# A change to a kernel

A Trainium2 kernel in raw Bass. Each change is traced through the code before it is run; then its result is given, and at the end why.

## The inputs

The reference program's inputs, by name, type and shape:

~~~text
x: float32 [32, 128, 256]
ctx_1024: float32 [32, 128, 256]
L0_ffn_Wr: float32 [256, 8]
L0_ffn_rb: float32 [8]
L0_ffn_W1: float32 [8, 256, 512]
L0_ffn_W2: float32 [8, 512, 256]
L0_ffn_W3: float32 [8, 256, 512]
L0_ffn_Ws1: float32 [256, 512]
L0_ffn_Ws2: float32 [512, 256]
L0_ffn_Ws3: float32 [256, 512]
L1_xattn_w_cq: float32 [256]
L1_xattn_b_cq: float32 []
L1_xattn_w_c: float32 [256]
L1_xattn_b_c: float32 []
L1_xattn_w_q: float32 [256]
L1_xattn_b_q: float32 []
L1_xattn_W_l: float32 [256, 1024]
L1_xattn_b_l: float32 [256]
L1_ffn_W_exp: float32 [256, 1024]
L1_ffn_b_exp: float32 [1024]
L1_ffn_up_weights: float32 [10, 512, 2, 2]
L1_ffn_up_bias: float32 [1024]
L1_ffn_down_weights: float32 [10, 512, 2, 2]
L1_ffn_W_con: float32 [1024, 256]
L1_ffn_b_con: float32 [256]
L1_ffn_down_bias: float32 [256]
~~~

## The kernel

This version passes the check below. Parts that the changes do not touch are left out, as marked.

~~~python
import concourse.bass as bass
from concourse import mybir
from contextlib import ExitStack
F32 = mybir.dt.float32
F16 = mybir.dt.float16
BF16 = mybir.dt.bfloat16
I32 = mybir.dt.int32
ALU = mybir.AluOpType
ACT = mybir.ActivationFunctionType
AX = mybir.AxisListType
MASK_AT, GATE_AT, SLOTS_AT, ROUTED_AT = 16, 22, 42, 48
P = 128
D = 256
C = D // P
EPS = 1e-5
HI, LO = 0, 1
PARTS = ((HI, HI), (HI, LO), (LO, HI))
PS = 4096.0
XS = 64.0
# ... lines 20 to 38 left out
def build_program(nc, x, ctx_in, Wr, rb, W1, W2, W3, Ws1, Ws2, Ws3, w_cq, b_cq, w_c, b_c, w_q, b_q,
                  WlT, b_l, WexpT, b_exp, up_w, up_bias, dn_w, W_con, b_con, dn_bias, out):
    NB = x.shape[0]
    E = W1.shape[0]
# ... lines 43 to 49 left out
    TOPK = 2
    NT = NB * TOPK + E
    NE = (NB * TOPK * P + E * (P - 1)) // P
# ... lines 53 to 55 left out
    sem = lambda name: ctx.enter_context(nc.semaphore(name))
    sems = lambda name, n: [sem(f"{name}{i}") for i in range(n)]
    per = lambda name, shape, dt=F32: ctx.enter_context(nc.sbuf_tensor(name, shape, dt))
# ... lines 59 to 67 left out
    with ctx:
        ident = per("ident", [P, P])
        mhalf = per("mhalf", [P, 1])
        epsc = per("epsc", [P, 1])
        spare = per("spare", [1, 3, 32])
        ones = per("ones", [P, P])
        logits = per("logits", [P, NB, E])
        gate = per("gate", [P, TOPK, NB])
        slot = per("slot", [P, TOPK, NB], I32)
        tile_expert = per("tile_expert", [1, NT], I32)
        wm = per("wm", [P, 3, E, 2, C * H], F16)
        first = per("first", [P, 2, D])
        shared = ctx.enter_context(ExitStack())
        per = lambda name, shape, dt=F32, scope=shared: scope.enter_context(nc.sbuf_tensor(name, shape, dt))
        stage = per("stage", [P, 4, C * H])
# ... lines 83 to 88 stand in the diff
            if eng is nc.vector:
                eng.memset(spare[:, 0, turn[0]:turn[0] + 1], 0.0)
            elif eng is nc.scalar:
                eng.copy(spare[:, 2, turn[0]:turn[0] + 1], ones[0:1, 0:1])
            else:
                eng.tensor_tensor(out=spare[:, 1, turn[0]:turn[0] + 1], in0=ones[0:1, 0:1], in1=ones[0:1, 0:1], op=ALU.mult)
# ... lines 95 to 99 left out
        s_first = sem("s_first")
        with ExitStack() as ph:
            sb = lambda name, shape, dt=F32: ph.enter_context(nc.sbuf_tensor(name, shape, dt))
            ps_ = lambda name, shape, dt=F32: ph.enter_context(nc.psum_tensor(name, shape, dt))
# ... lines 104 to 108 left out
            qs = sb("qs", [P, 2, NH, 4, DH], F16)
            ks = sb("ks", [P, 2, NH, 4, DH], F16)
            qT = sb("qT1", [P, 2, HH, P], F16)
            kT = sb("kT1", [P, 2, HH, P], F16)
            nmx = sb("nmx", [P, 2, 2, P // 2], BF16)
            mT = sb("mT", [P, 2, P], BF16)
            pT = sb("pT", [P, 2, 2, HP2, P])
# ... lines 116 to 124 stand in the diff
            st2 = sb("st2", [P, 4, 6])
            mv2 = sb("mv2", [P, 4, 2])
# ... lines 127 to 133 stand in the diff
            selb = sb("selb", [P, HP2, P], BF16)
            S = ps_("S", [P, 2, HP2, P])
# ... lines 136 to 141 left out
            s_wr, s_k0, s_kf = sem("s_wr"), sem("s_k0"), sem("s_kf")
            s_lx = sems("s_lx", NX)
            s_mv1, s_rs1, s_xn, s_qh, s_ql = (sem(n) for n in ("s_mv1", "s_rs1", "s_xn", "s_qh", "s_ql"))
            s_kv = sem("s_kv")
            s_tq, s_tk, s_eq, s_ek = (sem(n) for n in ("s_tq", "s_tk", "s_eq", "s_ek"))
# ... lines 147 to 152 left out
            s_x1st, s_h1st, s_h1Tst = sems("s_x1st", 2), sems("s_h1st", 2), sems("s_h1Tst", 2)
            CONSTS = 11
            heads = lambda a: a.rearrange("p (h d) -> p h d", h=NH)
            with nc.Block() as block:
                @block.sync
                def _(sp):
# ... lines 159 to 178 left out
                    for t in range(NB + 1):
                        load(t + 6)
                        if t == 6:
                            for j in range(2):
                                sp.wait_ge(s_x1st[j], 16)
                                sp.wait_ge(s_h1Tst[j], 16)
# ... lines 185 to 187 left out
                        if t < NB:
                            fill(t)
                            sp.wait_ge(s_x1, t + 1)
                            sp.dma_start(x1_d[t, :, :], x1[:, t % 2, :]).then_inc(s_x1st[t % 2], 16)
                        if t >= 1:
                            sp.wait_ge(s_h1, t)
                            sp.dma_start(h1_d[t - 1, :, :], h1[:, (t - 1) % 2, :]).then_inc(s_h1st[(t - 1) % 2], 16)
                            sp.wait_ge(s_h1l, t)
                            sp.dma_start(h1T_d[t - 1, :, :], hr[:, (t - 1) % 2, :, :, :]).then_inc(s_h1Tst[(t - 1) % 2], 16)
# ... lines 197 to 206 stand in the diff
                    G.memset(mhalf[:, :], -0.5).then_inc(s_c, 1)
                    G.memset(epsc[:, :], EPS).then_inc(s_c, 1)
                    G.memset(ones[:, :], 1.0).then_inc(s_c, 1)
                    G.memset(ident[:, :], 1.0).then_inc(s_k0, 1)
                    pool.wait_ge(s_k0, 1)
                    G.affine_select(out=ident[:, :], in_=ident[:, :], compare_op=ALU.is_equal, fill=0.0,
                                    base=0, pattern=[[-1, P]], channel_multiplier=1).then_inc(s_k0, 1)
                    def selectors():
                        for g in range(2):
                            rows = slice(g * P // 2, (g + 1) * P // 2)
                            pool.wait_ge(s_kf, 1)
                            pool.wait_ge(s_rs1, 4)
                            pool.wait_ge(s_k0, 2 + g)
                            G.affine_select(out=self_[rows, :, :], in_=self_[rows, :, :], compare_op=ALU.is_equal,
                                            fill=0.0, base=0, pattern=[[-1, HP2], [0, P]],
                                            channel_multiplier=1).then_inc(s_k0, 1)
                    pool.wait_ge(s_c, CONSTS)
                    def rstd(t, s_mv, s_rs, mv, rs):
                        if 0 <= t < NB:
                            k = t % 4
                            pool.wait_ge(s_mv, 2 * t + 2)
                            G.tensor_tensor(out=rs[:, k, 0:1], in0=mv[:, k, 1:2], in1=epsc[:, :], op=ALU.add).then_inc(s_rs, 1)
                            pool.wait_ge(s_rs, 2 * t + 1)
                            G.tensor_tensor(out=rs[:, k, 1:2], in0=rs[:, k, 0:1], in1=mhalf[:, :],
                                            op=ALU.pow).then_inc(s_rs, 1)
                    one = ones[:, 0:1].unsqueeze(1).broadcast_to([P, NH, DH])
                    one2 = ones[:, 0:1].unsqueeze(1).unsqueeze(1).broadcast_to([P, NH, 2, DH])
# ... lines 234 to 246 stand in the diff
                                            op=ALU.mult).then_inc(s_kv, 1)
                            pool.wait_ge(s_kv, 3 * t + 1)
                            G.tensor_tensor(out=ks[:, t % 2, :, 1, :], in0=heads(cb[:, t % NC, :]),
                                            in1=ks[:, t % 2, :, 0, :], op=ALU.subtract).then_inc(s_kv, 1)
                    def query_rest(t):
                        if 0 <= t < NB:
                            pool.wait_ge(s_qh, t + 1)
                            G.tensor_tensor(out=qs[:, t % 2, :, 2, :], in0=heads(xn[:, t % 2, :]),
                                            in1=qs[:, t % 2, :, 0, :], op=ALU.subtract).then_inc(s_ql, 1)
                    for t in range(-4, NB + 1):
                        rstd(t - 1, s_mv2, s_rs2, mv2, rs2)
# ... lines 258 to 264 stand in the diff
                            selectors()
                            pool.wait_ge(s_k0, 4)
# ... lines 267 to 273 stand in the diff
                    V.memset(va[:, :, :, DH + 1:2 * DH], 0.0).then_inc(s_c, 1)
                    V.memset(nmx[:, :, :, :], 0.0).then_inc(s_c, 1)
                    V.memset(zeros[:, :, :], 0.0).then_inc(s_c, 1)
                    dve.wait_ge(s_k0, 2)
                    V.tensor_copy(identh[:, :], ident[:, :]).then_inc(s_c, 1)
                    V.tensor_copy(identb[:, :], ident[:, :]).then_inc(s_c, 1)
                    def stats(t, src, st, mv, s_mv):
                        k = t % 4
                        V.bn_stats(st[:, k, :], src).then_inc(s_mv, 1)
                        dve.wait_ge(s_mv, 2 * t + 1)
                        V.bn_aggr(mv[:, k, :], st[:, k, :]).then_inc(s_mv, 1)
                    def input_stats(t):
                        if 0 <= t < NB:
                            dve.wait_ge(s_lx[t % NX], 32 * (t // NX + 1))
                            if t >= 4:
                                dve.wait_ge(s_xn, t - 3)
                            stats(t, xb[:, t % NX, :], st1, mv1, s_mv1)
# ... lines 291 to 313 left out
                    def attended(t):
                        if 0 <= t < NB:
# ... lines 316 to 323 left out
                            V.tensor_tensor(x1[:, t % 2, :], x1[:, t % 2, :], xb[:, t % NX, :], ALU.add).then_inc(s_x1, 1)
                            dve.wait_ge(s_x1, t + 1)
                            stats(t, x1[:, t % 2, :], st2, mv2, s_mv2)
                    def router(t):
                        if 0 <= t < NB:
                            dve.wait_ge(s_lg, t + 1)
                            V.tensor_scalar(logits[:, t, :], Ml, 1.0 / (16.0 * XS * WS), None, ALU.mult).then_inc(s_lc1, 1)
                    def second_rest(t):
                        if 0 <= t < NB:
                            dve.wait_ge(s_h1e, t + 1)
                            V.scalar_tensor_tensor(hr[:, t % 2, LO, :, :], Mv, XS, hr[:, t % 2, HI, :, :], ALU.mult,
                                                   ALU.subtract).then_inc(s_h1l, 1)
                    def router_weights():
                        dve.wait_ge(s_wr, 17)
                        V.scalar_tensor_tensor(wrp[:, LO, :, :], wr[:, :, :], WS, wrp[:, HI, :, :], ALU.mult,
                                               ALU.subtract).then_inc(s_wr, 1)
# ... lines 340 to 347 stand in the diff
                            selector()
# ... lines 349 to 354 left out
                        input_stats(t + 5)
# ... lines 356 to 362 left out
                def _(act):
                    A = nc.scalar
# ... lines 365 to 382 left out
                    def shift(t, h):
                        if 0 <= t < NB:
# ... lines 385 to 387 left out
                            A.copy(mT[:, h, :], TM).then_inc(s_em[h], 1)
                    def turned_values(t):
                        if 0 <= t < NB:
                            act.wait_ge(s_pv, 2 * t + 2)
                            A.copy(oT[:, :, :], O[:, :, :]).then_inc(s_oe, 1)
                    def second_rows(t):
                        if 0 <= t < NB:
                            act.wait_ge(s_h1t, t + 1)
                            if t >= 2:
                                act.wait_ge(s_h1Tst[t % 2], 16 * (t // 2))
                                act.wait_ge(s_lg, t - 1)
                            A.mul(hr[:, t % 2, HI, :, :], Mv, XS).then_inc(s_h1e, 1)
                    def query_high(t):
                        if 0 <= t < NB:
                            act.wait_ge(s_xn, t + 1)
                            if t >= 2:
# ... lines 404 to 409 stand in the diff
                            act.wait_ge(s_wr, 16)
                            A.mul(wrp[:, HI, :, :], wr[:, :, :], WS).then_inc(s_wr, 1)
# ... lines 412 to 427 left out
                def _(pe):
# ... lines 429 to 450 left out
                    def scores(t, h):
                        if 0 <= t < NB:
# ... lines 453 to 456 left out
                            for j in range(HP2):
                                for g in range(2):
                                    rows = slice(g * P // 2, (g + 1) * P // 2)
# ... lines 460 to 475 left out
                    def scores_turned(t, h):
                        if 0 <= t < NB:
# ... lines 478 to 482 left out
                            for j in range(HP2):
                                for g in range(2):
                                    rows = slice(g * P // 2, (g + 1) * P // 2)
                                    MM(ST[:, g, j, :], kT[rows, t % 2, HP2 * h + j, :], qT[rows, t % 2, HP2 * h + j, :],
                                       start=True, stop=False)
                                for g in range(2):
                                    rows = slice(g * P // 2, (g + 1) * P // 2)
# ... lines 490 to 547 left out
        with ExitStack() as ph:
# ... lines 549 to 585 left out
            s_xh3, s_fh, s_fl, s_wh, s_wl = (sem(n) for n in ("s_xh3", "s_fh", "s_fl", "s_wh", "s_wl"))
            s_ast, s_scat = sems("s_ast", 2), sems("s_scat", 4)
            NP = NB // 2
            onp = stage_on(NP)
# ... lines 590 to 595 left out
            with nc.Block() as block:
                @block.sync
                def _(sp):
# ... lines 599 to 604 left out
                    sp.dma_start(rbb[:, :], rb.rearrange("(o e) -> o e", o=1).broadcast_to([P, E])).then_inc(s_rb, 16)
                    for t in range(-4, NP + 1):
                        for n in split(t + 2):
                            weight(n)
# ... lines 609 to 614 stand in the diff
                        if t == NP - 1:
                            for k in range(4):
                                sp.wait_ge(s_scat[k], 64 * (NP // 4))
                            for i in range(2):
                                sp.dma_start(first[:, i, :], xs_d[i * P:(i + 1) * P, :]).then_inc(s_first, 16)
                        if 0 <= t < NP:
                            sp.wait_ge(s_ad, 2 * t + 2)
                            sp.dma_start(pairs(acc_d, t), ao[:, t % 2, :, :]).then_inc(s_ast[t % 2], 16)
                        if 0 <= t + 3 < NP:
# ... lines 624 to 632 stand in the diff
                        if t < NP:
                            pe.wait_ge(*loaded(t))
                            rows = hq if t == 0 else hp[:, t % 4, :, :, :, :]
# ... lines 636 to 690 left out
                def _(dve):
# ... lines 692 to 696 left out
                    TT, TS, RED = nc.vector.tensor_tensor, nc.vector.tensor_scalar, nc.vector.tensor_reduce
# ... lines 698 to 760 left out
                    def mul(t, h):
                        if t < NP:
                            dve.wait_ge(s_sl, 2 * t + h + 1)
                            if t >= 1:
                                dve.wait_ge(s_fh, 2 * t - 1 + h)
                                dve.wait_ge(s_fl, 2 * t - 1 + h)
                            nc.vector.scalar_tensor_tensor(hf[:, h, :, :], U[h][:, :, :], ES / (XS * WS),
                                                           sg[:, h, :, :], ALU.mult, ALU.mult).then_inc(s_ml, 1)
# ... lines 769 to 773 left out
                    def add(t, j):
                        if t >= 0:
# ... lines 776 to 778 left out
                            rows = xr[:, t % 4, :, :] if t else xq
# ... lines 780 to 830 left out
        per = lambda name, shape, dt=F32: ctx.enter_context(nc.sbuf_tensor(name, shape, dt))
# ... lines 832 to 849 left out
        with ExitStack() as ph:
# ... lines 851 to 875 left out
            s_yst = sems("s_yst", 2)
# ... lines 877 to 883 left out
            with nc.Block() as block:
                @block.sync
                def _(sp):
                    as_col = lambda a: a.rearrange("(c p) -> p c", p=P)
                    as_rows = lambda a, n: a.rearrange("(o d) -> o d", o=1).broadcast_to([P, n])
# ... lines 889 to 894 left out
                    for t in range(-2, NE + 1):
# ... lines 896 to 901 stand in the diff
                        if t + 4 < NE:
                            if t >= 2:
                                sp.wait_ge(s_xt, t + 1)
                            sp.dma_start(xe[:, t % 4, :], xs_d[(t + 4) * P:(t + 5) * P, :]).then_inc(s_xe[t % 4], 16)
# ... lines 906 to 913 stand in the diff
                        if t < NE:
                            if t < 2:
                                pe.wait_ge(s_first, 32)
                            else:
                                pe.wait_ge(s_xe[t % 4], 16 * ((t - 2) // 4 + 1))
                            rows = first[:, t, :] if t < 2 else xe[:, t % 4, :]
# ... lines 920 to 997 left out
                def _(dve):
                    STT = nc.vector.scalar_tensor_tensor
# ... lines 1000 to 1042 left out
                def _(pool):
# ... lines 1044 to 1056 left out
                    TT = nc.gpsimd.tensor_tensor
# ... lines 1058 to 1066 left out
                    def rotate(a, b, w, flip, t):
# ... lines 1068 to 1073 left out
                        TT(out=a, in0=t[0], in1=t[1], op=ALU.add).then_inc(s_bo, 1)
                        count[0] += 1
                        link(TT(out=b, in0=t[2], in1=t[3], op=ALU.add))
                    def between_blocks(mat, width, j, i):
                        st = 2 ** i
                        for q in range(FC // 2):
                            a = q // st * 2 * st + q % st
                            rotate(mat[:, a, :], mat[:, a + st, :],
# ... lines 1082 to 1087 stand in the diff
                        link(TT(out=bdiag[:, j, :].rearrange("p (b n) -> p b n", n=P),
                                in0=ident[:, :].unsqueeze(1).broadcast_to([P, FC, P]),
                                in1=ones[:, :].unsqueeze(1).broadcast_to([P, FC, P]), op=ALU.mult))
# ... lines 1091 to 1126 left out
                    TT(out=blb[:, :], in0=blb[:, :], in1=bl3[:, :], op=ALU.subtract).then_inc(s_b5, 1)
# ... lines 1128 to 1134 left out
                    TT(out=blb[64:P, :], in0=blb[64:P, :], in1=bl3[64:P, :], op=ALU.subtract).then_inc(s_b5, 1)
                    pool.wait_ge(s_b5, 12)
                    TT(out=bl3[64:P, :], in0=blb[64:P, :], in1=one[64:P, :], op=ALU.mult).then_inc(s_b5, 1)
# ... lines 1138 to 1144 stand in the diff
            yg = sb("yg", [P, 2, 2, TOPK, D])
            x2 = sb("x2", [P, 4, 2, D])
# ... lines 1147 to 1170 left out
            Tc, Tq = ps_("Tc", [P, C, 2, P]), ps_("Tq", [P, C, 2, P])
# ... lines 1172 to 1174 left out
            s_yg, s_x3st = sems("s_yg", 2), sems("s_x3st", 2)
            s_y1, s_x2, s_st5, s_mv5, s_ve5, s_rs5, s_c5, s_tp5 = (
                sem(f"s5_{n}") for n in ("y1", "x2", "st", "mv", "ve", "rs", "c5", "tp"))
            s_cw, s_qT, s_cT, s_S, s_nm, s_m5, s_pa, s_pr, s_pn, s_A, s_aT, s_U, s_uT, s_vT = (
# ... lines 1179 to 1189 left out
            with nc.Block() as block:
                @block.sync
                def _(sp):
                    for i in range(-4, NP + 2):
# ... lines 1194 to 1200 left out
                            sp.dma_start(cx[:, p % 3, :, :], pair(ctx_in, p)).then_inc(s_cx[p % 3], 16)
                        p = i - 2
# ... lines 1203 to 1215 stand in the diff
                            if p >= 2:
                                pool.wait_ge(s_x2, p - 1)
# ... lines 1218 to 1224 left out
                        if 0 <= p < NP:
                            pool.wait_ge(s_mv5, 2 * p + 2)
                            nc.gpsimd.tensor_tensor(out=rs5[:, p % 2, :, 0:1], in0=mv5[:, p % 2, :, 1:2],
                                                    in1=epsc[:, :].unsqueeze(1).broadcast_to([P, 2, 1]),
                                                    op=ALU.add).then_inc(s_ve5, 1)
                            pool.wait_ge(s_ve5, p + 1)
                            if p >= 2:
                                pool.wait_ge(s_c5, 2 * p - 2)
# ... lines 1233 to 1246 stand in the diff
                    RED, REC = nc.vector.tensor_reduce, nc.vector.reciprocal
# ... lines 1248 to 1253 left out
                    link(TS(wexp[:, 0, :], wmax[:, 2:4].bitcast(I32), EXP, None, ALU.logical_shift_right))
# ... lines 1255 to 1348 left out
                    for i in range(-2, NP + 2):
# ... lines 1350 to 1358 left out
                        if i == -1:
                            for k in range(2):
# ... lines 1361 to 1372 stand in the diff
                    for i in range(FC):
                        c, n = i * 2 // FC, i * 2 % FC * P
                        act.wait_ge(s_wt6, i + 1)
                        nc.scalar.mul(wup[:, c, HI, n:n + 2 * P], Z5[i % 2][:, 0, :],
# ... lines 1377 to 1419 left out
                    def gathered(p):
                        if 0 <= p < NP:
# ... lines 1422 to 1425 left out
                            for j in range(2):
                                nc.scalar.activation(be[:, p % 2, j, :], M5[:, j, :], ACT.Exp, bias=gm5[:, p % 2, j:j + 1],
                                                     accum_out=bs5[:, p % 2, j:j + 1]).then_inc(s_be, 1)
                    for i in range(-2, NP + 1):
                        weights(i)
                        attention(i)
                        scaled(i + 1)
# ... lines 1433 to 1442 stand in the diff
                        c, b = i * 2 // FC, i * 2 % FC
                        if i >= 2:
                            pe.wait_ge(s_we6, i - 1)
                        for j in range(2):
                            last = nc.tensor.transpose(Z5[i % 2][:, 0, j * P:(j + 1) * P],
                                                       wut[:, b + j, c * P:(c + 1) * P], ident[:, :])
# ... lines 1449 to 1530 left out
                    for i in range(-1, NP + 1):
# ... lines 1532 to 1534 left out
                        project_v(i - 1)
# ... lines 1536 to 1548 stand in the diff
            bo6 = sb("bo6", [P, 3, D])
            T6 = [ph.enter_context(nc.psum_tensor(f"T6{i}", [P, C, P], F32)) for i in range(2)]
            H6 = [ph.enter_context(nc.psum_tensor(f"H6{i}", [P, 2 * P], F32)) for i in range(4)]
            Y6 = [ph.enter_context(nc.psum_tensor(f"Y6{i}", [P, D], F32)) for i in range(2)]
            s_b6, BASE_B = s_kf, 2
# ... lines 1554 to 1559 stand in the diff
            s_x6h, BASE_X = s_xh3, 0
            s_gh, s_gl, BASE_G = s_fh, s_fl, 2 * NP
            RANGE6 = (-4, NP + 1, 4, NP - 4, 4)
            with nc.Block() as block:
                @block.sync
                def _(sp):
# ... lines 1566 to 1571 stand in the diff
                                         ).then_inc(s_l6[k], 16)
                        if isinstance(t, int) and t == -2:
                            sp.dma_start(bo6[:, 0, :], as_rows(b_con)).then_inc(s_w6, 16)
                            sp.dma_start(bo6[:, 1, :], as_rows(dn_bias)).then_inc(s_w6, 16)
                        if onp(t):
                            sp.wait_ge(s_o6, 2 * t + 2 + BASE_1)
# ... lines 1578 to 1600 left out
                def _(dve):
                    def stats(t, a):
                        if onp(t):
# ... lines 1604 to 1606 left out
                            for j in range(2):
                                dve.wait_ge(s_mv6, 4 * t + 1 + j + BASE_2)
                                take_wait(nc.vector)
                                nc.vector.bn_aggr(mv6[:, a, j, :], st6[:, a, j, :]).then_inc(s_mv6, 1)
                    def finish(t, a, j):
                        if onp(t):
                            dve.wait_ge(s_y6, 2 * t + 1 + j + BASE_2)
# ... lines 1614 to 1616 left out
                            nc.vector.scalar_tensor_tensor(o6[:, a % 2, j, :], Y6[j][:, :], wdesc[:, 1:2],
                                                           x6[:, a, j, :], ALU.mult, ALU.add).then_inc(s_a6, 1)
                            dve.wait_ge(s_a6, 2 * t + 1 + j + BASE_1)
                            nc.vector.tensor_tensor(o6[:, a % 2, j, :], o6[:, a % 2, j, :], bo6[:, 2, :],
                                                    ALU.add).then_inc(s_o6, 1)
                    def body(t, k):
# ... lines 1623 to 1644 stand in the diff
                                nc.vector.scalar_tensor_tensor(
                                    g6[:, k % 2, LO, 2 * q:2 * q + 2, :], gf[:, q, :, :], GS,
                                    g6[:, k % 2, HI, 2 * q:2 * q + 2, :], ALU.mult, ALU.subtract).then_inc(s_gl, 1)
                            if q == 1:
                                finish(t - 1, (k - 1) % 4, 0)
                                if not (whole(t) and t < 0):
                                    stats(t + 2, (k + 2) % 4)
                        finish(t - 1, (k - 1) % 4, 1)
                        if whole(t) and t == -1:
                            stats(1, 1)
# ... lines 1655 to 1669 stand in the diff
                                    act.wait_ge(s_h6, FC * t + b + 1 + BASE_2)
                                    act.wait_ge(s_gl, FC // 2 * (t - 1) + q + 1 + BASE_G)
                                    nc.scalar.activation(gf[:, q, j, :], H6[b % 4][:, :], ACT.Gelu, bias=bup[:, b:b + 1],
                                                         scale=wdesc[:, 0:1]).then_inc(s_g6, 1)
                                act.wait_ge(s_g6, FC * t + 2 * q + 2 + BASE_2)
                                if due(2 * t - 2):
                                    act.wait_ge(s_y6, 2 * t - 2 + BASE_2)
                                nc.scalar.mul(g6[:, k % 2, HI, 2 * q:2 * q + 2, :], gf[:, q, :, :], GS).then_inc(s_gh, 1)
                    steps(act, *RANGE6, body)
# ... lines 1679 to 1685 stand in the diff
                            for j in range(2):
                                for c in range(C):
                                    last = nc.tensor.transpose(T6[j][:, c, :], n6[:, k % 2, j, c * P:(c + 1) * P], ident[:, :])
                                last.then_inc(s_t6, 1)
                    def up(t, k, b):
                        if onp(t):
                            pe.wait_ge(s_e6, 2 * t + 2 + BASE_2)
                            if due(FC * t + b - 3):
                                pe.wait_ge(s_g6, FC * t + b - 3 + BASE_2)
# ... lines 1695 to 1701 stand in the diff
                        if onp(t):
                            pe.wait_ge(s_gl, FC // 2 * (t + 1) + BASE_G)
                            if due(2 * t - 1 + j):
                                pe.wait_ge(s_a6, 2 * t - 1 + j + BASE_1)
                            for i, (xp, wp) in enumerate(PARTS):
                                for b in range(FC // 2):
                                    last = nc.tensor.matmul(
                                        Y6[j][:, :], g6[:, k % 2, xp, half * FC // 2 + b, j * P:(j + 1) * P],
# ... lines 1710 to 1752 left out
~~~

## The check

Each version is built for the chip and then run in the instruction-level simulator with its race detector on. The run must end, and the outputs must be finite and agree with the reference within bounds. A version can fail by a data race, a semaphore race, a deadlock, NaN or inf, wrong values, a read of memory that it has not written, or a refusal by the build. The simulator fills memory that was never written with NaN and refuses most reads of bytes that still belong to an earlier tile. The race detector takes semaphore waits and drains, with what follows from them, as order. Queue order serves between TensorE's matmuls and transposes, except in the row-tile case below; on another engine it does not order a compute instruction's write after an earlier compute instruction's read, whatever the distance. It also counts as data races, when nothing orders them, two engines on one PSUM bank and 32-partition quadrant, reads included; two matmuls from different row tiles of one tiling mode into one bank and quadrant; and two Pool instructions in which different Q7 cores both read or both write the same 16 partitions, the cores being counted from each operand's start partition. A wait on an engine's compute instruction covers its earlier compute instructions. Most reads of SBUF or PSUM bytes last written under another tensor's name are refused, padding included.

## Change 1, to the kernel above

~~~diff
--- before.py
+++ after.py
@@ -83,6 +83,10 @@
         wsm = per("wsm", [P, 3, 2, C * H], F16)
         hq = per("hq", [P, 2, 2, C, P], F16)
         xq = per("xq", [P, 2, D])
+        x1 = per("x1", [P, 2, D])
+        h1 = per("h1", [P, 2, D])
+        hr = per("hr", [P, 2, 2, C, P], F16)
+        zeros = per("zeros", [P, 2, D])
         turn = [0]
         def take_wait(eng):
             turn[0] = (turn[0] + 1) % 32
@@ -116,9 +120,6 @@
             va = sb("va", [P, DEEP, NH, 2 * DH])
             oT = sb("oT", [P, HP2, P])
             rec = sb("rec", [P, 2, NH, 1])
-            x1 = sb("x1", [P, 2, D])
-            h1 = sb("h1", [P, 2, D])
-            hr = sb("hr", [P, 2, 2, C, P], F16)
             st1 = sb("st1", [P, 4, 6])
             mv1 = sb("mv1", [P, 4, 2])
             rs1 = sb("rs1", [P, 4, 2])
@@ -127,7 +128,6 @@
             rs2 = sb("rs2", [P, 4, 2])
             wr = sb("wr", [P, C, E])
             wrp = sb("wrp", [P, 2, C, E], F16)
-            zeros = sb("zeros", [P, 2, D])
             identh = sb("identh", [P, P], F16)
             identb = sb("identb", [P, P], BF16)
             self_ = sb("self", [P, HP2, P])
@@ -197,10 +197,6 @@
                     for i in range(NB, NT // 2):
                         sp.dma_start(xs_d[2 * P * i:2 * P * (i + 1), :].rearrange("(a p) d -> p a d", p=P),
                                      zeros[:, :, :]).then_inc(s_zero, 16)
-                    for j in range(2):
-                        sp.wait_ge(s_x1st[j], 16 * (NB // 2))
-                        sp.wait_ge(s_h1st[j], 16 * (NB // 2))
-                        sp.wait_ge(s_h1Tst[j], 16 * (NB // 2))
                 @block.gpsimd
                 def _(pool):
                     G = nc.gpsimd
@@ -234,13 +230,14 @@
                     def keys(t):
                         if 0 <= t < NB:
                             pool.wait_ge(s_lx[t % NX], 32 * (t // NX + 1))
-                            if t >= 1:
-                                pool.wait_ge(s_xn, t + 1)
+                            pool.wait_ge(s_xn, t + 1)
                             if t >= 2:
                                 pool.wait_ge(s_tk, 2 * t - 2)
                             G.tensor_tensor(out=ks[:, t % 2, :, 0:3:2, :],
                                             in0=heads(cb[:, t % NC, :]).unsqueeze(2).broadcast_to([P, NH, 2, DH]),
                                             in1=one2, op=ALU.mult).then_inc(s_kv, 1)
+                            if t == 0:
+                                query_rest(0)
                             if t >= DEEP:
                                 pool.wait_ge(s_pv, 2 * (t - DEEP) + 2)
                             G.tensor_tensor(out=va[:, t % DEEP, :, 0:DH], in0=heads(cb[:, t % NC, :]), in1=one,
@@ -258,7 +255,8 @@
                         if t == -4:
                             rstd(0, s_mv1, s_rs1, mv1, rs1)
                         keys(t + 3)
-                        query_rest(t + 3)
+                        if t + 3 > 0:
+                            query_rest(t + 3)
                         if t >= -3:
                             rstd(t + 4, s_mv1, s_rs1, mv1, rs1)
                         if t == -3:
@@ -267,7 +265,6 @@
                 @block.vector
                 def _(dve):
                     V = nc.vector
-                    V.memset(self_[:, :, :], 1.0).then_inc(s_kf, 1)
                     V.memset(qs[:, :, :, 3, :], 0.0).then_inc(s_c, 1)
                     V.memset(ks[:, :, :, 3, :], 0.0).then_inc(s_c, 1)
                     V.memset(va[:, :, :, DH:DH + 1], 1.0).then_inc(s_c, 1)
@@ -340,8 +337,9 @@
                     def selector():
                         dve.wait_ge(s_k0, 4)
                         V.tensor_copy(selb[:, :, :], self_[:, :, :]).then_inc(s_kf, 1)
+                    input_stats(0)
+                    V.memset(self_[:, :, :], 1.0).then_inc(s_kf, 1)
                     dve.wait_ge(s_c, CONSTS)
-                    input_stats(0)
                     for t in range(-4, NB + 2):
                         router(t - 2)
                         if t == -1:
@@ -404,6 +402,8 @@
                                 act.wait_ge(s_tq, 2 * t - 2)
                             A.copy(qs[:, t % 2, :, 0:2, :],
                                    heads(xn[:, t % 2, :]).unsqueeze(2).broadcast_to([P, NH, 2, DH])).then_inc(s_qh, 1)
+                    act.wait_ge(s_k0, 2)
+                    A.activation(spare[:, 2, 0:1], ident[0:1, 0:1], ACT.Exp)
                     act.wait_ge(s_c, CONSTS)
                     for t in range(-4, NB + 1):
                         if t == -2:
@@ -609,6 +609,10 @@
                         if 1 <= t + 4 < NP:
                             if t >= 0:
                                 sp.wait_ge(s_ad, 2 * t + 2)
+                            if t + 4 == NP - 1:
+                                for j in range(2):
+                                    sp.wait_ge(s_h1Tst[j], 16 * (NB // 2))
+                                    sp.wait_ge(s_x1st[j], 16 * (NB // 2))
                             sp.dma_start(hp[:, t % 4, :, :, :, :].rearrange("p t l c n -> p t (l c n)"),
                                          pairs(h1T_d, t + 4)).then_inc(s_hl[t % 4], 16)
                             sp.dma_start(xr[:, t % 4, :, :], pairs(x1_d, t + 4)).then_inc(s_hl[t % 4], 16)
@@ -624,9 +628,10 @@
                             a = (t + 3) % 4
                             if t >= 1:
                                 sp.wait_ge(s_scat[a], 64 * ((t + 3) // 4))
+                            if t + 3 == NP - 1:
+                                for j in range(2):
+                                    sp.wait_ge(s_h1st[j], 16 * (NB // 2))
                             sp.dma_start(ht[:, a, :, :], pairs(h1_d, t + 3)).then_inc(s_ht[a], 16)
-                    for j in range(2):
-                        sp.wait_ge(s_ast[j], 16 * (NP // 2))
                 @block.tensor
                 def _(pe):
                     def up(t, h):
@@ -896,6 +901,8 @@
                         if t == 8:
                             small_weights()
                         if t == NE - 6:
+                            for j in range(2):
+                                sp.wait_ge(s_ast[j], 16 * (NP // 2))
                             for p in range(3):
                                 sp.dma_start(ax[:, p, :, :], pair(acc_d, p)).then_inc(s_ax[p], 16)
                                 sp.dma_start(cx[:, p, :, :], pair(ctx_in, p)).then_inc(s_cx[p], 16)
@@ -906,8 +913,6 @@
                         if t >= 1:
                             sp.wait_ge(s_yc, t)
                             sp.dma_start(ys_d[(t - 1) * P:t * P, :], ye[:, (t - 1) % 2, :]).then_inc(s_yst[(t - 1) % 2], 16)
-                    for j in range(2):
-                        sp.wait_ge(s_yst[j], 16 * ((NE + 1 - j) // 2))
                 @block.tensor
                 def _(pe):
                     def input_rows(t):
@@ -1082,6 +1087,8 @@
                                    lambda f: big[:, j, i, q, f:f + 1].broadcast_to([P, width]), j == 1,
                                    [bt4[:, x, 0:width] for x in range(4)])
                     load(0)
+                    for j in range(2):
+                        pool.wait_ge(s_ast[j], 16 * (NP // 2))
                     load(1)
                     pool.wait_ge(s_bl, 16 * 11)
                     for j in range(2):
@@ -1138,7 +1145,10 @@
         st6 = per("st6", [P, 4, 2, 6])
         mv6 = per("mv6", [P, 4, 2, 2])
         rs6 = per("rs6", [P, 4, 2, 2])
+        T6s0 = per("T6s0", [P, 2, C, 2, P], F16)
         s_mv6, s_rs6, BASE_2 = s_mv1, s_rs1, 2 * NB
+        s_n6, s_t6, s_e6, BASE_1 = s_xn, s_tq, s_eq, NB
+        s_x6h = s_xh3
         with ExitStack() as ph:
             sb = lambda name, shape, dt=F32: ph.enter_context(nc.sbuf_tensor(name, shape, dt))
             ps_ = lambda name, shape: ph.enter_context(nc.psum_tensor(name, shape, F32))
@@ -1203,13 +1213,13 @@
                         if 0 <= p < NP:
                             sp.wait_ge(s_x3, p + 1)
                             sp.dma_start(pair(x3_d, p), x3[:, p % 2, :, :]).then_inc(s_x3st[p % 2], 16)
-                        if i == NP - 2:
+                        if i == 4:
                             sp.wait_ge(s_x3st[0], 16)
                             sp.dma_start(first[:, :, :], pair(x3_d, 0)).then_inc(s_first, 16)
-                    for j in range(2):
-                        sp.wait_ge(s_x3st[j], 16 * (NP // 2))
                 @block.gpsimd
                 def _(pool):
+                    for j in range(2):
+                        pool.wait_ge(s_yst[j], 16 * ((NE + 1 - j) // 2))
                     for i in range(-3, NP + 1):
                         p = i + 3
                         if 0 <= p < NP:
@@ -1233,14 +1243,15 @@
                             nc.gpsimd.tensor_tensor(out=rs5[:, p % 2, :, 1:2], in0=rs5[:, p % 2, :, 0:1],
                                                     in1=mhalf[:, :].unsqueeze(1).broadcast_to([P, 2, 1]),
                                                     op=ALU.pow).then_inc(s_rs5, 1)
-                    pool.wait_ge(s_mv6, 4 + BASE_2)
-                    nc.gpsimd.tensor_tensor(out=rs6[:, 0, :, 0:1], in0=mv6[:, 0, :, 1:2],
-                                            in1=epsc[:, :].unsqueeze(1).broadcast_to([P, 2, 1]),
-                                            op=ALU.add).then_inc(s_rs6, 1)
-                    pool.wait_ge(s_rs6, 1 + BASE_2)
-                    nc.gpsimd.tensor_tensor(out=rs6[:, 0, :, 1:2], in0=rs6[:, 0, :, 0:1],
-                                            in1=mhalf[:, :].unsqueeze(1).broadcast_to([P, 2, 1]),
-                                            op=ALU.pow).then_inc(s_rs6, 1)
+                        if i == 8:
+                            pool.wait_ge(s_mv6, 4 + BASE_2)
+                            nc.gpsimd.tensor_tensor(out=rs6[:, 0, :, 0:1], in0=mv6[:, 0, :, 1:2],
+                                                    in1=epsc[:, :].unsqueeze(1).broadcast_to([P, 2, 1]),
+                                                    op=ALU.add).then_inc(s_rs6, 1)
+                            pool.wait_ge(s_rs6, 1 + BASE_2)
+                            nc.gpsimd.tensor_tensor(out=rs6[:, 0, :, 1:2], in0=rs6[:, 0, :, 0:1],
+                                                    in1=mhalf[:, :].unsqueeze(1).broadcast_to([P, 2, 1]),
+                                                    op=ALU.pow).then_inc(s_rs6, 1)
                 @block.vector
                 def _(dve):
                     TT, TS, STT = nc.vector.tensor_tensor, nc.vector.tensor_scalar, nc.vector.scalar_tensor_tensor
@@ -1361,12 +1372,23 @@
                                 dve.wait_ge(s_whi, BASE_H + FC + k + 1)
                                 STT(wdp[:, k, LO, :], half(wdn, k), wscale[:, 0, 1:2].bitcast(F32), wdp[:, k, HI, :],
                                     ALU.mult, ALU.subtract).then_inc(s_we6, 1)
-                    dve.wait_ge(s_first, 48)
-                    for j in range(2):
-                        nc.vector.bn_stats(st6[:, 0, j, :], first[:, j, :]).then_inc(s_mv6, 1)
-                    for j in range(2):
-                        dve.wait_ge(s_mv6, 1 + j + BASE_2)
-                        nc.vector.bn_aggr(mv6[:, 0, j, :], st6[:, 0, j, :]).then_inc(s_mv6, 1)
+                        if i == 6:
+                            dve.wait_ge(s_first, 48)
+                            for j in range(2):
+                                nc.vector.bn_stats(st6[:, 0, j, :], first[:, j, :]).then_inc(s_mv6, 1)
+                            for j in range(2):
+                                dve.wait_ge(s_mv6, 1 + j + BASE_2)
+                                nc.vector.bn_aggr(mv6[:, 0, j, :], st6[:, 0, j, :]).then_inc(s_mv6, 1)
+                        if i == 10:
+                            dve.wait_ge(s_rs6, 2 + BASE_2)
+                            for j in range(2):
+                                TS(first[:, j, :], first[:, j, :], mv6[:, 0, j, 0:1], rs6[:, 0, j, 1:2],
+                                   ALU.subtract, ALU.mult).then_inc(s_n6, 1)
+                        if i == NP:
+                            for j in range(2):
+                                dve.wait_ge(s_x6h, 1 + j)
+                                STT(T6s0[:, LO, :, j, :], Tc[:, :, j, :], XS, T6s0[:, HI, :, j, :], ALU.mult,
+                                    ALU.subtract).then_inc(s_e6, 1)
                 @block.scalar
                 def _(act):
                     act.wait_ge(s_wch, BASE_C + SCALED_AT)
@@ -1433,10 +1455,15 @@
                         attended(i)
                         gathered(i)
                         plain(i + 1)
+                        if i == NP - 1:
+                            act.wait_ge(s_t6, 2 + BASE_2)
+                            for j in range(2):
+                                nc.scalar.mul(T6s0[:, HI, :, j, :], Tc[:, :, j, :], XS).then_inc(s_x6h, 1)
                         if i == -2:
                             for k in range(2):
                                 nc.scalar.mul(wdp[:, k, HI, :], half(wdn, k),
                                               wscale[:, 0, 1:2].bitcast(F32)).then_inc(s_whi, 1)
+                    nc.scalar.activation(spare[:, 2, 0:1], ones[0:1, 0:1], ACT.Gelu)
                 @block.tensor
                 def _(pe):
                     for i in range(FC):
@@ -1536,13 +1563,20 @@
                         transpose_weights(i)
                         row_maxima(i)
                         transpose_rows(i + 1)
+                        if i == NP - 1:
+                            pe.wait_ge(s_n6, 2 + BASE_1)
+                            pe.wait_ge(s_cT, NP)
+                            for j in range(2):
+                                for c in range(C):
+                                    last = nc.tensor.transpose(Tc[:, c, j, :], first[:, j, c * P:(c + 1) * P], ident[:, :])
+                                last.then_inc(s_t6, 1)
                         values(i)
                         project_c(i - 1)
         with ExitStack() as ph:
             sb = lambda name, shape, dt=F32: ph.enter_context(nc.sbuf_tensor(name, shape, dt))
             x6 = sb("x6", [P, 4, 2, D])
             n6 = sb("n6", [P, 2, 2, D])
-            T6s = sb("T6s", [P, 2, 2, C, 2, P], F16)
+            T6s = [T6s0, sb("T6s1", [P, 2, C, 2, P], F16)]
             gf = sb("gf", [P, 4, 2, 2 * P])
             g6 = sb("g6", [P, 2, 2, FC, 2 * P], F16)
             o6 = sb("o6", [P, 2, 2, D])
@@ -1554,6 +1588,7 @@
             s_w6, BASE_W = s_ws, 48
             s_l6, BASE_L = s_lx, 32 * (NB // NX)
             whole = lambda t: isinstance(t, int)
+            turns = lambda t: onp(t) and not (whole(t) and t == 0)
             s_n6, s_t6, s_e6, s_a6, s_o6, BASE_1 = s_xn, s_tq, s_eq, s_rc, s_x1, NB
             s_h6, s_g6, s_y6 = s_sc, s_exp, s_pv
             s_ost, BASE_S = s_x1st, 16 * (NB // 2)
@@ -1566,6 +1601,9 @@
                     as_rows = lambda a: a.rearrange("(o d) -> o d", o=1).broadcast_to([P, D])
                     def body(t, k):
                         if onp(t + 4):
+                            if whole(t) and t == 0:
+                                for j in range(2):
+                                    sp.wait_ge(s_x3st[j], 16 * (NP // 2))
                             if due(2 * t + 2):
                                 sp.wait_ge(s_o6, 2 * t + 2 + BASE_1)
                             sp.dma_start(x6[:, k, :, :], x3_d[bass.ds((t + 4) * 2, 2), :, :].rearrange("t p n -> p t n")
@@ -1623,22 +1661,21 @@
                         if isinstance(t, int) and t == 1:
                             dve.wait_ge(s_b6, 1 + BASE_B)
                         q = lambda n: (k + n) % 4
-                        if onp(t + 1):
+                        if turns(t + 1):
                             a = q(1)
                             dve.wait_ge(s_rs6, 2 * t + 4 + BASE_2)
                             if due(2 * t):
                                 dve.wait_ge(s_t6, 2 * t + BASE_2)
-                            rows = first if whole(t) and t == -1 else x6[:, a, :, :]
-                            for j in range(2):
-                                nc.vector.tensor_scalar(n6[:, a % 2, j, :], rows[:, j, :], mv6[:, a, j, 0:1],
+                            for j in range(2):
+                                nc.vector.tensor_scalar(n6[:, a % 2, j, :], x6[:, a, j, :], mv6[:, a, j, 0:1],
                                                         rs6[:, a, j, 1:2], ALU.subtract, ALU.mult).then_inc(s_n6, 1)
                         for q in range(FC // 2):
-                            if q == 2 and onp(t + 1):
+                            if q == 2 and turns(t + 1):
                                 for j in range(2):
                                     a = (k + 1) % 2
                                     dve.wait_ge(s_x6h, 2 * t + 3 + j + BASE_X)
-                                    nc.vector.scalar_tensor_tensor(T6s[:, a, LO, :, j, :], T6[j][:, :, :], XS,
-                                                                   T6s[:, a, HI, :, j, :], ALU.mult,
+                                    nc.vector.scalar_tensor_tensor(T6s[a][:, LO, :, j, :], T6[j][:, :, :], XS,
+                                                                   T6s[a][:, HI, :, j, :], ALU.mult,
                                                                    ALU.subtract).then_inc(s_e6, 1)
                             if onp(t):
                                 dve.wait_ge(s_gh, FC // 2 * t + q + 1 + BASE_G)
@@ -1655,15 +1692,14 @@
                     steps(dve, *RANGE6, body)
                 @block.scalar
                 def _(act):
-                    nc.scalar.activation(spare[:, 2, 0:1], ones[0:1, 0:1], ACT.Gelu)
                     def body(t, k):
                         for q in range(FC // 2):
-                            if q == 2 and onp(t + 1):
+                            if q == 2 and turns(t + 1):
                                 for j in range(2):
                                     act.wait_ge(s_t6, 2 * t + 3 + j + BASE_2)
                                     if due(FC * t):
                                         act.wait_ge(s_h6, FC * t + BASE_2)
-                                    nc.scalar.mul(T6s[:, (k + 1) % 2, HI, :, j, :], T6[j][:, :, :], XS).then_inc(s_x6h, 1)
+                                    nc.scalar.mul(T6s[(k + 1) % 2][:, HI, :, j, :], T6[j][:, :, :], XS).then_inc(s_x6h, 1)
                             if onp(t):
                                 for j in range(2):
                                     b = 2 * q + j
@@ -1679,7 +1715,7 @@
                 @block.tensor
                 def _(pe):
                     def tr(t, k):
-                        if onp(t):
+                        if turns(t):
                             pe.wait_ge(s_n6, 2 * t + 2 + BASE_1)
                             if due(2 * t):
                                 pe.wait_ge(s_e6, 2 * t + BASE_2)
@@ -1695,7 +1731,7 @@
                             for i, (wp, xp) in enumerate(PARTS):
                                 for c in range(C):
                                     last = nc.tensor.matmul(H6[b % 4][:, :], wup[:, c, wp, b * P:(b + 1) * P],
-                                                            T6s[:, k % 2, xp, c, :, :], start=i == 0 and c == 0,
+                                                            T6s[k % 2][:, xp, c, :, :], start=i == 0 and c == 0,
                                                             stop=i == 2 and c == C - 1)
                             last.then_inc(s_h6, 1)
                     def down(t, k, j, half):
~~~

### Trace

1. Hunks in order.
- x1, h1, hr and zeros move from phase 1's scope to `shared`.
- The closing waits on s_x1st, s_h1st and s_h1Tst leave phase 1.
- keys(0) waits s_xn and calls query_rest(0). The loop skips that call for t + 3 = 0.
- The memset of self_ moves behind input_stats(0), both ahead of the CONSTS wait.
- ACT gains an Exp into spare.
- Phase 2 sync waits the three store semaphores at its last pair and drops the s_ast wait.
- s_ast goes to phase 3 (sync at t == NE-6, Pool before load(1)). s_yst goes to phase 4's Pool.
- T6s0 is new and persistent, and s_n6, s_t6, s_e6 and s_x6h get early names.
- The load of `first` moves to i == 4. Its statistics, rstd, normalise, transpose, ACT mul and DVE STT move to i = 6, 8, 10, NP-1, NP-1 and NP, through PSUM Tc.
- The s_x3st wait goes to phase 6, t == 0. Gelu moves to the end of phase 4's ACT.
- Phase 6 skips t = 0 with `turns`, and T6s becomes a list.

2. Does the constant count still hold? s_c receives 3 increments from Pool (mhalf, epsc, ones) and 8 from DVE (qs, ks, va twice, nmx, zeros, identh, identb). That is 11 = CONSTS. self_ increments s_kf, and it is written before the Pool's `wait_ge(s_kf, 1)` can pass. input_stats(0) needs only its s_lx load, so moving it earlier blocks nothing.

3. Can keys(0) and query_rest(0) deadlock? Pool at t = -4 runs rstd(0), then at t = -3 keys(0) waits s_xn >= 1. xn(0) depends on rstd(0), which has been issued. query_rest(0) waits s_qh >= 1, and query_high(0) waits s_xn >= 1. ACT's new `wait_ge(s_k0, 2)` precedes a read of ident, and Pool raises s_k0 to 2 before its CONSTS wait. No cycle in the printed lines.

4. Are phase 2 loads ordered behind phase 1 stores? The full waits come only at pair NP-1, tiles NB-2 and NB-1. For h1T, second_rows(NB-1) and second_rows(NB-2) on ACT wait `16 * (t // 2)`, which covers stores up to tile NB-3. Pair NP-2 is tiles NB-4 and NB-3, so it is covered. The matching slot waits for x1 and h1 are in left-out lines. The sources now live in `shared`, so a store still in flight reads bytes that are still allocated.

5. Which removed waits leave a scoped source? ao (phase 2), ye (phase 3) and x3 (phase 4) are not hoisted. For x3, the final wait is on phase 6's sync at t == 0, while ACT there writes gf once s_h6 allows. yg takes 2·2·2·256·4 = 8192 bytes and x2 takes 8192. In phase 6, x6 takes 8192, n6 4096 and T6s1 2048, so gf spans offsets 14336 to 22528. If x3 followed x2 at 16384, gf's q = 1 part would overwrite it without having waited s_x3st. The lines placing x3 are left out, so this remains possible, not shown. ao and ye cannot be placed either.

6. Counts of the early row path. s_first is 32 after the two loads, then 48. At sync i == 4 the wait `s_x3st[0], 16` concerns store 0. Reuse of x3 slot 0 by p = 2 should already need store 0; that wait is unseen. s_mv6 gets 4 increments, and Pool waits 4 + BASE_2. s_rs6 gets 2, and DVE at i == 10 waits 2 + BASE_2 before the in-place TS on `first`, which also follows the statistics through s_mv6. s_n6 rises by 2 and PE waits 2 + BASE_1. The two `last.then_inc(s_t6, 1)` give 2, and ACT waits 2 + BASE_2. s_x6h gives 1 and 2. s_e6 gives 2, which phase 6's `up` at t = 0 expects. At t = 0 the next DVE wait is `2 * t + 3 + j`, so 3 and 4. All agree.

7. Is Pool's wait at i == 8 a cycle? It waits for DVE's i == 6, which waits for the load sync issues at i == 4. DVE's i == 10 waits for Pool's i == 8. Each looks back, so the printed lines show none.

8. What about PSUM? Tc is [P, C, 2, P] in F32: 2·2·128·4 = 2048 bytes per partition, so the two halves j share a bank (or at most straddle banks together, since c is the outer index). In phase 6, by contrast, j had its own tensor T6[j]. PE finishes both halves before ACT starts, since ACT waits for 2.

9. ACT then runs, without a wait between them, `nc.scalar.mul(T6s0[:, HI, :, j, :], Tc[:, :, j, :], XS)` for j = 0 and j = 1, each incrementing s_x6h. DVE runs `dve.wait_ge(s_x6h, 1 + j)` and then STT on `Tc[:, :, j, :]`. With j = 0 the wait passes at s_x6h = 1, when ACT's j = 1 read of Tc has only begun. DVE reads Tc[:, :, 0, :] while ACT reads Tc[:, :, 1, :]: same bank, all four quadrants, two engines. The Trainium skill's PSUM page says ScalarE reading with VectorE reading one bank and quadrant raises PSUM_COLLISION even on disjoint columns, and the check counts reads.

10. Does something else order them? DVE does this at i == NP, ACT at i == NP-1. An earlier DVE wait on an ACT instruction issued after the muls would cover the j = 1 mul. ACT at NP-1 has weights, attention, scaled, attended, gathered and plain before the muls. In the loop only the wdp muls at i == -2 stand after, and these do not apply at NP-1; the Gelu behind the loop carries no increment. What else DVE awaits at i = NP stands in lines that are left out. The printed lines show no such order: the only wait tied to these reads is 1 + j.

11. Other new accesses. T6s0 is written HI by ACT and LO by DVE before `up` reads it behind s_e6. Tc's earlier readers are meant to be closed by `wait_ge(s_cT, NP)`, whose increment is unseen. The spare writes stay in column 2 on ACT. Operand kinds match those used before in phase 6, so the build has no visible ground for refusal.

12. Weighing. Counts and values hold, so wrong values or a hang are unlikely. The foremost fault is the ACT and DVE reading of Tc's one bank at j = 0, followed by the possible reuse of x3, ao or ye under a store in flight. Both would be reported as data races. The forecast is a data race, with doubt because left-out DVE waits could order the first and the layout could avoid the second.

Verdict before the run: it fails with a data race (chance of passing: 36 in 100).

### Result

The version failed with a data race.

~~~text
PsumBankConflict: PSUM bank conflict (core 0): DVE READ(Tc) and the earlier Activation READ(Tc) both use PSUM bank 0, partitions 0-31, and nothing orders them: the earlier instruction is Activation instruction #847 and engine DVE is only synchronized with Activation instructions through #846.
Prior Instruction I-23785 : ACT Activation out=[dt.float16@T6s0_set+128:[[1024, 128], [256, 2], [1, 128]]] in=[dt.float32@Tc_set+128:[[512, 128], [256, 2], [1, 128]], 0, 64, 0] func=ActivationFunctionType.Identity  update:S[s_xh3]++1
Current Instruction I-23361 : DVE TensorScalarPtr wait:S[s_xh3]>=1 out=[dt.float16@T6s0_set+512:[[1024, 128], [256, 2], [1, 128]]] in=[dt.float32@Tc_set:[[512, 128], [256, 2], [1, 128]], 64, dt.float16@T6s0_set:[[1024, 128], [256, 2], [1, 128]]] op0=AluOpType.mult reverse0=False op1=AluOpType.subtract reverse1=False apply_transpose=False is_tensor_scalar_addr=False is_scalar_tensor_tensor=True is_tensor_tensor_scan=False negate_second_output=False  update:S[s_eq]++1
~~~

## Trying a fix

Step 9 found it: #847, the Activation read at Tc+128, is the j = 1 mul. DVE's S[s_xh3]>=1 covers only #846, the j = 0 mul. The first DVE read must wait for both muls, so the count becomes 2. Phase 6 uses separate T6[j] tensors.

~~~diff
--- before.py
+++ after.py
@@ -1387,5 +1387,5 @@
                         if i == NP:
                             for j in range(2):
-                                dve.wait_ge(s_x6h, 1 + j)
+                                dve.wait_ge(s_x6h, 2)
                                 STT(T6s0[:, LO, :, j, :], Tc[:, :, j, :], XS, T6s0[:, HI, :, j, :], ALU.mult,
                                     ALU.subtract).then_inc(s_e6, 1)
~~~

With the count at 2, both ACT reads of Tc precede both DVE reads. The muls wait only for s_t6, which PE raises from rows normalised at i == 10, so no cycle appears, and the totals of s_xh3 and s_eq stay as they were. What remains is step 5: a store from x3 still in flight while phase 6 writes over it, or another hidden race in phase 6. The placement is left out, so some doubt stays. Chance of passing: 77 in 100.

The patched version passed the check.

The run confirms that counting both muls orders the two DVE reads of Tc, and that no hidden fault follows in this check; the patched version was not run on a chip. The patch cures the fault. It gives up the overlap of the j = 0 STT with the j = 1 mul, which was the conflict itself. The two halves j in separate banks would be another place to mend, if a bank is free for the second. The wait at j = 1 is redundant.

## Why change 1 failed

Two engines on one PSUM bank and 32-partition quadrant need an order even when both read and their columns are disjoint. The check states this, and the Trainium skill's PSUM page states it for the chip, where an overlap would raise an error and mostly return wrong data to the readers. Before the change, this row pair went through a separate tensor per j, likely in different banks, so a wait per j served.

The trace in hindsight. Step 9 decided it, on the bank size from step 8; both hold.

Step 10 left open whether unprinted DVE waits order the pair; the message settles that they do not.

Step 5's doubt about `x3` rested on a supposed layout, and it could not place `ao` and `ye`. The patched version keeps those store waits where the change moved them and passes, so that check finds no fault there; nothing is shown for a chip. The counts and wait chains of steps 2, 3, 6 and 7 agree with that pass too. Steps 4, 5 and 11 leaned partly on left-out lines.

To carry over. When work that used one PSUM tensor per index is moved into halves of one bank, check that a per-index wait still keeps one engine's next access apart from the other's current one: bank and quadrant count, not columns.
